# A change to a kernel

A Trainium2 kernel in raw Bass. Each change is traced through the code before it is run; then its result is given, and at the end why.

## The inputs

From the reference program:

~~~python
kernel_name = 'mk_seq_postln_d1_jaxref_r4_feef26'
_drawn_inputs = setup_inputs
def setup_inputs(seed: int=0):
    np.random.seed(seed)
    _w = jnp.asarray
    def _L0_attn_setup():
        import jax, jax.numpy as jnp
        import numpy as np
        B, N, C = (8, 1024, 256)
        key = jax.random.key(seed)
        k1, k2, k3 = jax.random.split(key, 3)
        x = jax.random.normal(k1, (B, N, C), dtype=jnp.float32)
        w_qkv = jax.random.normal(k2, (3 * C, C), dtype=jnp.float32) * C ** (-0.5)
        w_conv1 = jax.random.normal(k3, (C,), dtype=jnp.float32) * C ** (-0.5)
        return {'x': x, 'w_qkv': w_qkv, 'w_conv1': w_conv1}
    _L0_attn_in = _L0_attn_setup()
    def _L0_ffn_setup():
        import jax, jax.numpy as jnp
        import numpy as np
        D = 256
        H = 192
        E = 8
        K = 2
        NS = 2
        ROUTE_SCALE = 1.0
        def _gated_mlp(x, w1, w2):
            h = x @ w1.T
            y, g = jnp.split(h, 2, axis=-1)
            return y * jax.nn.silu(g) @ w2.T
        key = jax.random.key(seed)
        ks = jax.random.split(key, 6)
        s = 0.02
        return {'x': jax.random.normal(ks[0], (2, 256, D), jnp.float32), 'gate_w': jax.random.normal(ks[1], (E, D), jnp.float32) * s, 'W1': jax.random.normal(ks[2], (E, 2 * H, D), jnp.float32) * s, 'W2': jax.random.normal(ks[3], (E, D, H), jnp.float32) * s, 'Ws1': jax.random.normal(ks[4], (2 * NS * H, D), jnp.float32) * s, 'Ws2': jax.random.normal(ks[5], (D, NS * H), jnp.float32) * s}
    _L0_ffn_in = _L0_ffn_setup()
    _d = {'L0_attn_x': _L0_attn_in['x'], 'L0_attn_w_qkv': _L0_attn_in['w_qkv'], 'L0_attn_w_conv1': _L0_attn_in['w_conv1'], 'L0_ffn_gate_w': _L0_ffn_in['gate_w'], 'L0_ffn_W1': _L0_ffn_in['W1'], 'L0_ffn_W2': _L0_ffn_in['W2'], 'L0_ffn_Ws1': _L0_ffn_in['Ws1'], 'L0_ffn_Ws2': _L0_ffn_in['Ws2']}
    _x0 = _d['L0_attn_x']
    _d['L0_attn_x'] = jax.random.normal(jax.random.fold_in(jax.random.key(seed), 1), (2, 2048, 256), dtype=_x0.dtype)
    del _x0
    return _d
def setup_inputs(seed=0):
    import zlib
    import numpy as np
    out = dict(_drawn_inputs(seed))
    spreads = {}
    factors = {'L0_ffn_gate_w': 8.0,
     'L0_ffn_W1': 8.0,
     'L0_ffn_W2': 8.0,
     'L0_ffn_Ws1': 2.875,
     'L0_ffn_Ws2': 2.794}
    for name, (base, spread) in spreads.items():
        noise = np.random.default_rng([zlib.crc32(name.encode()), seed]).standard_normal(out[name].shape)
        drawn = base * np.exp(spread * noise) if base else spread * noise
        out[name] = jnp.asarray(drawn.astype(out[name].dtype))
    for name, factor in factors.items():
        out[name] = (out[name] * factor).astype(out[name].dtype)
    return out
~~~

## The kernel

This version passes the check below. Parts that the changes do not touch are left out, as marked.

~~~python
from contextlib import ExitStack
import numpy as np
import concourse.bass as bass
import concourse.mybir as mybir
F32 = mybir.dt.float32
F32R = mybir.dt.float32r
I32 = mybir.dt.int32
BF16 = mybir.dt.bfloat16
ALU = mybir.AluOpType
ACT = mybir.ActivationFunctionType
AX = mybir.AxisListType
RMAX = bass.bass_isa.ReduceOp.max
RADD = bass.bass_isa.ReduceOp.add
P = 128
B, N, C = 2, 2048, 256
TB = N // P
NT = B * TB
KC = C // P
E, K, H = 8, 2, 192
F = 2 * H
HS = 384
MC = HS // P
G = 4
GT = G * P
NG = NT // G
NP = NG // 2
EPS = 1e-5
NEAREST = 1.5 * 2.0 ** 23
SCALE = float(C) ** -0.5
CAP = B * N + P
BLOCKS = (K * B * N + E * (P - 1)) // P
NBK = -(-BLOCKS // 4) * 4
PAIRS = NBK // 2
IDLE = NBK - K * B * N // P
ROWS = E * CAP + IDLE * P
CX = C + 2 + E
DUMMY = K * B * N
OUTS = DUMMY + NBK * P
HR = H - P
RING = 1536
FULL = 16
FULL_AFTER = 3
PHASES = NG - FULL_AFTER + 3
# ... lines 44 to 54 stand in the diff
    return 16 * sum(width(i) for i in range(j % 4, j + 1, 4))
def post_norm_layer(nc, x, w_qkv, w_kv_t, w_conv, gate_t, w1_t, w2_t, ws1_t, ws2_t, out):
    rows_in = nc.dram_tensor("rows_in", [ROWS, CX], F32, kind="Internal").ap()
    rows_out = nc.dram_tensor("rows_out", [OUTS, C], F32, kind="Internal").ap()
    with ExitStack() as ctx:
        def sb(name, shape, dt=F32):
            return ctx.enter_context(nc.sbuf_tensor(name, shape, dt))
        def sem(name):
            return ctx.enter_context(nc.semaphore(name))
        def pair(name):
            return [sem(f"{name}_even"), sem(f"{name}_odd")]
        xs = sb("xs", [P, NT, C])
        w1hi, w1lo = (sb(f"w1{n}", [P, E, KC, F], F32R) for n in ("hi", "lo"))
        w2hi, w2lo = (sb(f"w2{n}", [P, E, C], F32R) for n in ("hi", "lo"))
        w2rhi, w2rlo = (sb(f"w2r{n}", [P, E, C], F32R) for n in ("hi", "lo"))
        ws1hi, ws1lo = (sb(f"ws1{n}", [P, KC, 2 * HS], F32R) for n in ("hi", "lo"))
        ws2hi, ws2lo = (sb(f"ws2{n}", [P, MC, C], F32R) for n in ("hi", "lo"))
        x2 = [sb(f"x2_{n}", [P, G, CX]) for n in range(2)]
        xthi, xtlo = (sb(f"xt{n}", [P, KC, GT], F32R) for n in ("hi", "lo"))
        hthi, htlo = (sb(f"ht{n}", [P, MC, GT], F32R) for n in ("hi", "lo"))
        mix = sb("mix", [P, 4, GT])
        stage = sb("stage", [P, 2, 3072])
        ones = sb("ones", [P, P])
        ident = sb("ident", [P, P])
        gatef = sb("gatef", [P, KC, E])
        gate = sb("gate", [P, KC, 2, E], F32R)
        wcol = sb("wcol", [P, KC])
        epst = sb("epst", [P, 1])
        tok = sb("tok", [P, B, TB])
        tok2 = sb("tok2", [P, B, TB])
        lv = sb("lv", [P, B, TB])
        att = sb("att", [P, C])
        small = sb("small", [P, B, 8])
        bst = sb("bst", [P, G, 6])
        mv = sb("mv", [P, NT, 2])
        rstd = sb("rstd", [P, NT])
        minus = sb("minus", [P, NT])
        row0 = sb("row0", [P, C])
        junk = sb("junk", [P, 2, C])
        sums1 = sb("sums1", [P, C])
        rowsum = sb("rowsum", [P, NT])
# ... lines 96 to 143 left out
        brow = sb("brow", [1, NBK], I32)
        bexpf = sb("bexpf", [P, NBK])
        pack = sb("pack", [1, NBK // 4])
        packed = sb("packed", [1, NBK // 4], I32)
        bank = ctx.enter_context(nc.psum_tensor("bank", [P, 8, 512], F32))
        banks = [bank[:, n] for n in range(8)]
        wq = mix[:, 0, :].rearrange("p (k c) -> p k c", k=KC)
        wv = mix[:, 1, :].rearrange("p (k c) -> p k c", k=KC)
        wkt = mix[:, 2, :].rearrange("p (k c) -> p k c", k=KC)
        sg = [mix[:, n, :] for n in range(2)]
        prod = [mix[:, 2 + n, :] for n in range(2)]
        first = x2[0][:, 0, 0:C]
        wide = [x2[n][:, 1, 0:C] for n in range(B)]
        tall = [x2[0][:, 2, 0:C], junk[:, 0, :]]
        grow = [mix[:, 0, n * C:(n + 1) * C] for n in range(B)]
        tri = sums1[:, 0:P]
        prow = [mix[:, 3, 0:C], sums1[:]]
        work = stage[:].rearrange("p h f -> p (h f)")
        xq = [work[:, n * 4 * CX:(n + 1) * 4 * CX].rearrange("p (b c) -> p b c", b=4) for n in range(2)]
        at_sg = 2 * 4 * CX
        at_prod = at_sg + 2 * 2 * H
        at_y = at_prod + 2 * 4 * P
        bsg = [work[:, at_sg + n * 2 * H:at_sg + (n + 1) * 2 * H].rearrange("p (b f) -> p b f", b=2) for n in range(2)]
        bprod = [work[:, at_prod + n * 4 * P:at_prod + (n + 1) * 4 * P].rearrange("p (b f) -> p b f", b=2)
                 for n in range(2)]
        ring = [work[:, n * RING:(n + 1) * RING] for n in range(3)]
        padded = work[:, 3 * RING:3 * RING + B * TB * 32].rearrange("p (b t m) -> p b t m", b=B, m=32)
        wvt = work[:, 3 * RING + B * TB * 32:4 * RING].rearrange("p (k c) -> p k c", k=KC)
        agent = padded[:, :, :, 0]
        by = [work[:, at_y + n * 2 * C:at_y + (n + 1) * 2 * C] for n in range(4)]
        xthif, xtlof = (w[:].rearrange("p k t -> p (k t)") for w in (xthi, xtlo))
        hthif, htlof = (w[:].rearrange("p m t -> p (m t)") for w in (hthi, htlo))
        bxhi, bxlo = ([w[:, n * 2 * C:(n + 1) * 2 * C] for n in range(2)] for w in (xthif, xtlof))
        bhhi = [hthif[:, n * 4 * P:(n + 1) * 4 * P].rearrange("p (b k t) -> p b k t", b=2, k=2) for n in range(2)]
        bhlo = [htlof[:, n * 2 * P:(n + 1) * 2 * P].rearrange("p (b t) -> p b t", b=2) for n in range(2)]
        ln2 = [ln2t[:, n] for n in range(5)]
        spare_mix = mix[:].rearrange("p n t -> p (n t)").rearrange("p (k j c) -> p k j c", k=K, c=C)
        def last_results(n, k):
            tiles = slice(2 * (n % 2), 2 * (n % 2) + 2)
            return x2[k][:, tiles, 0:C] if n < 2 else spare_mix[:, k, tiles]
        tokf = tok[:].rearrange("p b t -> p (b t)")
        bank_x, bank_h = banks[0:2], [bank[:, 2 + 2 * n:4 + 2 * n] for n in range(2)]
        bank_t, bank_y = banks[6], banks[7]
        bank_last = banks[0]
        s_x = [sem(f"x_loaded{n}") for n in range(NG)]
        s_wq, s_wk, s_wv, s_wvt, s_gate = (sem(f"{n}_loaded") for n in ("wq", "wk", "wv", "wv_t", "gate"))
        s_raw = [sem(f"raw_loaded{n}") for n in range(10)]
        s_whi, s_wlo, s_ghi, s_glo = sem("weights_hi"), sem("weights_lo"), sem("gate_hi"), sem("gate_lo")
        s_mem, s_zero, s_set = sem("cleared"), sem("padding_cleared"), sem("constants")
        s_pad = sem("padding_written")
        s_a, s_apsum = sem("conv_spread"), sem("agent_row")
        s_dve, s_pe, s_act = ([sem(f"att{b}_{n}") for b in range(B)] for n in ("vector", "tensor", "scalar"))
        s_dot = sem("token_dots")
        s_tsh, s_tex, s_trc, s_tok = (sem(f"token_{n}") for n in ("shift", "exp", "reciprocal", "softmax"))
        s_add, s_nm, s_sq = sem("att_added"), sem("ln1_mean"), sem("ln1_squares")
        s_row0, s_row1 = sem("value_row0"), sem("value_row1")
        s_first = [sem(f"first_tiles_{n}") for n in ("scalar", "vector")]
        s_x2, s_xtp, s_xhi, s_xt = sem("x2"), sem("x2t_psum"), sem("x2t_hi"), sem("x2t")
        s_rs, s_vareps = sem("ln1_rstd"), sem("ln1_var_eps")
        s_lg, s_m = sem("logits"), sem("chosen")
        s_pos, s_slot, s_sc = sem("positions"), sem("slots"), pair("scattered")
        s_lsum, s_top8, s_idx, s_sel, s_place, s_tmp = (
            sem(f"route_{n}") for n in ("logits", "top8", "index", "masks", "places", "terms"))
        s_newton = [sem(f"ln1_newton{n}") for n in range(4)]
        s_h, s_sg, s_pr = sem("hidden_psum"), sem("silu"), sem("product")
        s_hhi, s_ht = sem("hidden_hi"), sem("hidden")
        s_z = [sem(f"shared_psum{u}") for u in range(2)]
        s_zev = [sem(f"shared_added{u}") for u in range(2)]
        s_tb, s_tbl, s_pack = sem("table_steps"), sem("block_table"), sem("experts_packed")
        s_entry, s_table = sem("block_entries"), sem("table_psum")
        s_ends = sem("ends_of_regions")
        s_same, s_row, s_to = sem("second_choices"), sem("block_rows"), sem("block_places")
        s_ld = [sem(f"rows_loaded{n}") for n in range(4)]
        s_bxp, s_bxhi, s_bx = sem("rows_t_psum"), sem("rows_t_hi"), sem("rows_t")
        s_bh, s_bsg, s_bpr = sem("expert_hidden"), sem("expert_silu"), sem("expert_product")
        s_bhp, s_bhhi, s_bht = sem("expert_ht_psum"), sem("expert_ht_hi"), sem("expert_ht")
        s_by, s_byev = sem("expert_out"), sem("expert_row")
        s_st = [sem(f"rows_stored{n}") for n in range(4)]
        s_below, s_tanh, s_weight = sem("logits_below"), sem("tanh"), sem("row_weights")
        s_soft = [sem(f"row_{n}") for n in ("denominators", "reciprocals", "exps", "sums", "shares", "seconds")]
        s_got = [sem(f"results_added{q}") for q in range(NG - 2)]
        s_last_in = [[sem(f"last_results{n}_{k}") for k in range(K)] for n in range(4)]
        s_last_x = [sem(f"last_added{k}") for k in range(K)]
        s_bst, s_var, s_std = sem("ln2_sums"), sem("ln2_stats"), sem("ln2_std")
        s_vare, s_rough, s_last = sem("ln2_var_eps"), sem("ln2_rough"), sem("last_tiles_ready")
        s_n = [sem(f"ln2_newton{n}") for n in range(3)]
        s_r = [sem(f"ln2_root{n}") for n in range(3)]
        s_fine, s_centre = sem("ln2_rstd"), sem("last_centred")
        s_shift = sem("ln2_shift")
        s_fin, s_out, s_tick = sem("ln2_ready"), sem("out_stored"), sem("wait_taken")
        block = ctx.enter_context(nc.Block())
        DVE = ["g_row", "g", "max", "rcp", "col", "lmax", "mrow", "neg", "prcp", "s_row", "s"]
        PE = ["g", "g_spread", "logits", "col", "r", "lmax_t", "lmax_b", "psum", "s_spread", "value"]
        SCALAR = ["exp", "p"]
        def dve(name):
            return 1 + DVE.index(name)
        def pe_at(name):
            return 1 + PE.index(name)
        def act_at(name):
            return 1 + SCALAR.index(name)
        LN_AHEAD = 2
        EARLY = 10
        DOTS = ([("agent", 0, t) for t in range(TB)] + [("agent", 1, t) for t in range(EARLY)]
                + [("logit", 0, t) for t in range(TB)] + [("agent", 1, t) for t in range(EARLY, TB)]
                + [("logit", 1, t) for t in range(TB)])
        def dot_at(kind, b, t):
            return 1 + DOTS.index((kind, b, t))
        token_bank, max_bank, sum_bank = (banks[5], banks[3]), (banks[6], banks[3]), (banks[7], banks[3])
        NEWTONS = [(0, 2 * G), (2 * G, 4 * G), (4 * G, 6 * G), (6 * G, 7 * G), (7 * G, NT)]
        MEASURED = {19: (0, 0), 20: (0, 1), 21: (1, 0), 22: (1, 1), 24: (2, 0), 25: (2, 1), 27: (3, 0), 28: (3, 1),
                    31: (4, 0), 32: (4, 1), 36: (5, 0)}
        SCALED = {24: 0, 30: 1}
        FINISHED = {25: (0, 0), 26: (0, 1), 27: (1, 0), 28: (1, 1), 31: (2, 0), 32: (2, 1), 33: (3, 0)}
        STATS = [(q, h) for q in range(NG) for h in range(2)]
        def newton_of(t):
            return [n for n, (first, last) in enumerate(NEWTONS) if first <= t < last][0]
        def stat_at(q, h):
            return 1 + STATS.index((q, h))
        SPANS = [slice(0, FULL), slice(FULL, NBK)]
        def spread(n, k):
            at, size = n * F, SPANS[n].stop - SPANS[n].start
            return banks[3][:, at + k * size:at + (k + 1) * size]
        def hidden(g, m):
            return MC * g + m
        def buf(g, m):
            return hidden(g, m) % 2
        def result_bank(j):
            return bank_last if j == PAIRS - 1 else bank_y
        def pairs(step):
            for j in range(PAIRS + 2):
                step(j, lambda d, j=j: j + d if 0 <= j + d < PAIRS else None)
        def parts(s1, s2, a, b, r):
            return ([s1[:].rearrange("p k f -> p (k f)"), s2[:].rearrange("p m c -> p (m c)")]
                    + [a[:, 2 * n:2 * n + 2].rearrange("p e k f -> p (e k f)") for n in range(4)]
                    + [w[:, 4 * n:4 * n + 4].rearrange("p e c -> p (e c)") for w in (b, r) for n in range(2)])
        HI = parts(ws1hi, ws2hi, w1hi, w2hi, w2rhi)
        LO = parts(ws1lo, ws2lo, w1lo, w2lo, w2rlo)
        PIECES = len(HI)
        DMAS = [1, 1, 2, 2, 2, 2, 1, 1, 2, 2]
        RAW = [ring[n % 3][:, 0:HI[n].shape[1]] for n in range(PIECES)]
        @block.sync
        def _(sp):
            def load_x(q):
                b, t = q * G // TB, q * G % TB
                sp.dma_start(xs[:, q * G:(q + 1) * G, :],
                             x[b].rearrange("(p j) c -> p j c", j=TB)[:, t:t + G, :]).then_inc(s_x[q], 16)
            def room_for(n):
                if n >= 3:
                    sp.wait_ge(s_wlo, n - 2)
            sp.dma_start(wq, w_qkv[0:C].rearrange("(k p) c -> p k c", p=P)).then_inc(s_wq, 16)
            sp.dma_start(wcol[:], w_conv).then_inc(s_wq, 16)
            for q in range(NP):
                load_x(q)
            sp.dma_start(wkt, w_kv_t[:, 0:C].rearrange("(k p) c -> p k c", p=P)).then_inc(s_wk, 16)
            sp.dma_start(wv, w_qkv[2 * C:3 * C].rearrange("(k p) c -> p k c", p=P)).then_inc(s_wv, 16)
            for q in range(NP, NG):
                load_x(q)
            sp.dma_start(RAW[0].rearrange("p (k f) -> p k f", k=KC),
                         ws1_t.rearrange("(k p) f -> p k f", p=P)).then_inc(s_raw[0], 16)
            sp.dma_start(gatef[:], gate_t.rearrange("(k p) e -> p k e", p=P)).then_inc(s_gate, 16)
            sp.dma_start(RAW[1].rearrange("p (m c) -> p m c", m=MC),
                         ws2_t.rearrange("(m p) c -> p m c", p=P)).then_inc(s_raw[1], 16)
            sp.dma_start(wvt, w_kv_t[:, C:2 * C].rearrange("(k p) c -> p k c", p=P)).then_inc(s_wvt, 16)
            for n in range(4):
                room_for(2 + n)
                for e in range(2):
                    sp.dma_start(RAW[2 + n].rearrange("p (e k f) -> p e k f", e=2, k=KC)[:, e],
                                 w1_t[2 * n + e].rearrange("(k p) f -> p k f", p=P)).then_inc(s_raw[2 + n], 16)
            for n in range(2):
                room_for(6 + n)
                sp.dma_start(RAW[6 + n].rearrange("p (e c) -> p e c", e=4),
                             w2_t[4 * n:4 * n + 4, 0:P].rearrange("e p c -> p e c")).then_inc(s_raw[6 + n], 16)
# ... lines 316 to 323 left out
            def load_rows(j):
# ... lines 325 to 327 left out
                for b in range(2 * j, 2 * j + width(j)):
                    r = sp.value_load(brow[0:1, b:b + 1], min_val=0, max_val=ROWS - P)
                    sp.dma_start(xq[j // 2 % 2][:, b % 4], rows_in[bass.ds(r, P), :]).then_inc(s_ld[j % 4], 16)
# ... lines 331 to 338 left out
            for j in range(4, FULL // 2):
                load_rows(j)
                for e in range((j - 4) * share_of, (j - 3) * share_of):
                    r = sp.value_load(zrow[0:1, e:e + 1], min_val=0, max_val=ROWS - P)
                    sp.dma_start(rows_in[bass.ds(r, P), :], clear[:]).then_inc(s_pad, 16)
# ... lines 344 to 347 left out
            for j in range(FULL // 2, PAIRS):
# ... lines 349 to 370 left out
            load_last(3, PAIRS)
# ... lines 372 to 379 left out
        def _(pool):
# ... lines 381 to 412 left out
            def low(n):
                pool.wait_ge(s_whi, n + 1)
                size = HI[n].shape[1]
                width = size if n < 6 else 2 * P
                for at in (slice(c, c + width) for c in range(0, size, width)):
                    ins = pool.tensor_tensor(LO[n][:, at], RAW[n][:, at], HI[n][:, at].bitcast(F32), ALU.subtract)
                ins.then_inc(s_wlo, 1)
# ... lines 420 to 438 left out
            token_shift(1)
            low(3)
            low(4)
            rough_rstd(0)
            pool.wait_ge(s_first[1], 2)
            token_softmax(1)
            low(5)
            rough_rstd(1)
            pool.wait_ge(s_rs, 4)
            for q in range(NG):
                pool.wait_ge(s_slot, q + 1)
                for t in range(G):
                    if t == 2 and 0 < q < NG - 2:
                        rough_rstd(q + 2)
                    for k in range(K):
                        pool.indirect_dma_start(
                            rows_in[0:E * CAP, :], bass.IndirectOffsetOnAxis(slot[:, q * G + t, k:k + 1], 0),
                            x2[q % 2][:, t, :], None).then_inc(s_sc[q % 2], 16)
                if q == 0:
                    rough_rstd(2)
                elif q < 5:
                    low(5 + q)
            results = rows_out[0:DUMMY].rearrange("(k b p j) c -> k b p j c", k=K, b=B, p=P)
            def add_results(q, k):
                if k:
                    pool.wait_ge(s_got[q], 16)
                pool.dma_start(xs[:, q * G:(q + 1) * G, :], results[k, q * G // TB][:, q * G % TB:q * G % TB + G],
                               accum_op=ALU.add).then_inc(s_got[q], 16)
            def rough_rstd2(n):
                first, last = NEWTONS[n]
                tiles = slice(first, last)
                pool.wait_ge(s_var, stat_at(last // G - 1, 1))
                pool.tensor_scalar(ln2[0][:, tiles], mv[:, tiles, 1], EPS, None, ALU.add).then_inc(s_vare, 1)
                pool.wait_ge(s_vare, n + 1)
                pool.tensor_tensor(ln2[1][:, tiles], ln2[0][:, tiles], half[:, 0:last - first], ALU.pow).then_inc(s_rough, 1)
            ADDS = {12: (0, 0), 13: (1, 0), 14: (0, 1), 16: (1, 1), 17: (2, 0), 19: (2, 1), 20: (3, 0), 22: (3, 1), 24: (4, 0),
                    26: (4, 1), 28: (5, 0), 30: (5, 1)}
            ROUGH = {21: 0, 27: 1}
            for j in range(PAIRS):
                if j % 2 == 0:
# ... lines 479 to 486 stand in the diff
                if j in ADDS:
                    q, k = ADDS[j]
                    if k == 0:
                        for n in range(4):
                            pool.wait_ge(s_st[n], stored(n, closed_pairs(max(q + 1, FULL_AFTER - 1))))
                        for u in range(2):
                            pool.wait_ge(s_zev[u], q + 1)
                    add_results(q, k)
        @block.scalar
        def _(act):
            def high(n):
                act.wait_ge(s_raw[n], 16 * DMAS[n])
                act.activation(HI[n], RAW[n], ACT.Copy).then_inc(s_whi, 1)
            def token_exp(b):
                act.wait_ge(s_tsh, b + 1)
                act.activation(tok[:, b, :], tok2[:, b, :], ACT.Exp).then_inc(s_tex, 1)
            def channel_exp(b):
                act.wait_ge(s_dve[b], dve("max"))
                if b:
                    act.wait_ge(s_pe[0], pe_at("col"))
                act.activation(att[:], banks[4][:, 0:C], ACT.Exp, bias=small[:, b, 0:1],
                               accum_out=small[:, b, 1:2]).then_inc(s_act[b], 1)
            def value_exp(b):
                act.wait_ge(s_dve[b], dve("neg"))
                act.activation(agent[:, b, :], lv[:, b, :], ACT.Exp, bias=small[:, b, 5:6],
                               accum_out=small[:, b, 6:7]).then_inc(s_act[b], 1)
            def statistics(g, parts=1):
                size = G // parts
                for part in range(parts):
                    tiles = slice(g * G + part * size, g * G + (part + 1) * size)
                    act.wait_ge(s_add, tiles.stop)
                    act.activation(nmean[:, tiles], rowsum[:, tiles], ACT.Copy, scale=-1.0 / C).then_inc(s_nm, 1)
                    act.wait_ge(s_nm, part + 1 if g == 0 else g + 2)
                    for t in range(tiles.start, tiles.stop):
                        if t >= 2:
                            act.wait_ge(s_sq, t - 1)
                        act.activation(squares[:, t % 2], xs[:, t, :], ACT.Square, bias=nmean[:, t:t + 1],
                                       accum_out=square[:, t:t + 1]).then_inc(s_sq, 1)
            token_exp(0)
            channel_exp(0)
            high(0)
            act.wait_ge(s_gate, 16)
            act.activation(gate[:, :, 0, :], gatef[:], ACT.Copy).then_inc(s_ghi, 1)
# ... lines 530 to 538 left out
            def normalise(g):
# ... lines 540 to 543 left out
                for t in range(G):
                    tile = g * G + t
                    ins = act.activation(x2[g % 2][:, t, 0:C], xs[:, tile, :], ACT.Identity,
                                         bias=minus[:, tile:tile + 1], scale=rstd[:, tile:tile + 1])
                ins.then_inc(s_x2, 1)
            def rows_hi(g):
                for k in range(KC):
                    act.wait_ge(s_xtp, KC * g + k + 1)
                    act.activation(xthi[:, k, :], banks[k][:], ACT.Copy).then_inc(s_xhi, 1)
# ... lines 553 to 555 left out
            def hidden_hi(g, m):
                act.wait_ge(s_pr, hidden(g, m) + 1)
                act.activation(hthi[:, m, :], prod[buf(g, m)], ACT.Copy).then_inc(s_hhi, 1)
            def block_hi(j):
                act.wait_ge(s_bxp, j + 1)
                act.activation(bxhi[j % 2][:, 0:C * width(j)], bank_x[j % 2][:, 0:C * width(j)], ACT.Copy).then_inc(s_bxhi, 1)
# ... lines 562 to 570 left out
            for g in range(NG):
# ... lines 572 to 576 left out
                if g != 1 and g + 1 < NG:
                    normalise(g + 1)
                hidden_hi(g, 1)
                if g == 1:
                    normalise(2)
                silu(g, 2)
                hidden_hi(g, 2)
                if g + 1 < NG:
                    rows_hi(g + 1)
                else:
                    block_hi(0)
                    block_hi(1)
                if g == 0:
                    value_exp(1)
                    act.preload_act_table(ACT.Silu)
                if g == 1:
                    act.wait_ge(s_pe[1], pe_at("value"))
                    act.activation(att[:], banks[3][:, 0:C], ACT.Copy).then_inc(s_row1, 1)
                if g + LN_AHEAD < NG:
                    statistics(g + LN_AHEAD)
            def finish_tiles(tiles):
                act.wait_ge(s_shift, newton_of(tiles[0]) + 1)
                for t in tiles:
                    ins = act.activation(xs[:, t, :], xs[:, t, :], ACT.Identity, bias=ln2[4][:, t:t + 1],
                                         scale=ln2[3][:, t:t + 1])
                ins.then_inc(s_fin, 1)
            def halves(q, h):
                return range(q * G + 2 * h, q * G + 2 * h + 2)
            def step(i, at):
                if (j := at(1)) is not None and j > 1:
                    block_hi(j)
                if (j := at(0)) is not None:
                    act.wait_ge(s_bh, j + 1)
                    act.activation(bsg[j % 2][:, 0:width(j)], bank_h[j % 2][:, 0:width(j), H:F], ACT.Silu).then_inc(s_bsg, 1)
                if (j := at(-1)) is not None:
                    act.wait_ge(s_bhp, j + 1)
                    act.activation(bhhi[j % 2].rearrange("p b k t -> p (b k t)")[:, 0:C * width(j)],
                                   bank_t[:, 0:C * width(j)], ACT.Copy).then_inc(s_bhhi, 1)
                if (j := at(0)) is not None and j % 2 == 0:
                    act.wait_ge(s_below, j // 2 + 1)
                    act.activation(tanh[:], below[:], ACT.Tanh, scale=0.5).then_inc(s_tanh, 1)
# ... lines 618 to 632 stand in the diff
            def deviations(n):
                first, last = NEWTONS[n]
                act.wait_ge(s_var, max(stat_at(t // G, t % G // 2) for t in range(first, last)))
                act.activation(ln2[0][:, first:last], mv[:, first:last, 1], ACT.Sqrt, bias=epst[:], scale=0.25).then_inc(s_std, 1)
            def finish(q):
                for h in range(2):
                    finish_tiles(halves(q, h))
            finish_tiles(halves(3, 1))
            deviations(2)
            finish(4)
            deviations(3)
            finish(5)
            finish(6)
            deviations(4)
            act.activation(ln2[4][:, NT - G:NT - G + 1], mv[:, NT - G, 0:1], ACT.Copy, scale=-1.0).then_inc(s_centre, 1)
            act.wait_ge(s_centre, 1)
            act.activation(xs[:, NT - G, :], xs[:, NT - G, :], ACT.Identity,
                           bias=ln2[4][:, NT - G:NT - G + 1]).then_inc(s_centre, 1)
            act.wait_ge(s_centre, 2)
            act.wait_ge(s_fine, len(NEWTONS))
            act.activation(xs[:, NT - G, :], xs[:, NT - G, :], ACT.Copy, scale=ln2[3][:, NT - G:NT - G + 1]).then_inc(s_fin, 1)
        @block.tensor
        def _(pe):
            pe.wait_ge(s_wq, 32)
            pe.wait_ge(s_a, 1)
            for k in range(KC):
                mm = pe.matmul(banks[0][:, 0:C], first[:, k * P:(k + 1) * P], wq[:, k, :],
                               start=(k == 0), stop=(k == KC - 1))
            mm.then_inc(s_apsum, 1)
            def weighted_sum(bank, b, tiles, kind=None):
                for t in tiles:
                    if kind:
                        pe.wait_ge(s_dot, dot_at(kind, b, t))
                    q = slice(t % 4 * 32, t % 4 * 32 + 32)
                    mm = pe.matmul(bank[q, 0:C], padded[:, b, t, :], xs[:, b * TB + t, :], start=(t < 4),
                                   stop=(t >= TB - 4))
                return mm
            def rows_to_columns(at, rows):
                for k in range(KC):
                    mm = pe.matmul(at[:, k * P:(k + 1) * P], rows[:, k * P:(k + 1) * P], ones[:], start=True, stop=True)
                return mm
            def with_matrix(row, spread, matrix):
                for k in range(KC):
                    mm = pe.matmul(row, spread[:, k * P:(k + 1) * P], matrix[:, k, :], start=(k == 0), stop=(k == KC - 1))
                return mm
# ... lines 678 to 683 left out
            def token_column(b):
                pe.wait_ge(s_act[b], act_at("exp"))
                for k in range(KC):
                    mm = pe.matmul(banks[3][:, k * P:(k + 1) * P], att[0:1, k * P:(k + 1) * P], ones[0:1, :],
                                   start=True, stop=True)
                mm.then_inc(s_pe[b], 1)
# ... lines 690 to 738 left out
            def first_transposes():
                for t in range(G):
                    pe.wait_ge(s_first[t // 2], t % 2 + 1)
                    for k in range(KC):
                        mm = pe.transpose(banks[k][:, t * P:(t + 1) * P], x2[0][:, t, k * P:(k + 1) * P], ident[:])
                        if t == G - 1:
                            mm.then_inc(s_xtp, 1)
            def transposes(g):
                pe.wait_ge(s_x2, g)
                for k in range(KC):
                    for t in range(G):
                        mm = pe.transpose(banks[k][:, t * P:(t + 1) * P], x2[g % 2][:, t, k * P:(k + 1) * P], ident[:])
                    mm.then_inc(s_xtp, 1)
            def logits_of(g):
# ... lines 753 to 755 left out
                for t in range(G):
                    steps = [(xt, k) for xt in (xthi, xtlo) for k in range(KC)]
                    for a, (xt, k) in enumerate(steps):
                        mm = pe.matmul(banks[2][:, t * 2 * E:(t + 1) * 2 * E], xt[:, k, t * P:(t + 1) * P],
                                       gate[:, k].rearrange("p h e -> p (h e)"),
                                       start=(a == 0), stop=(a == len(steps) - 1))
                mm.then_inc(s_lg, 1)
            def first_layer(g, m):
# ... lines 764 to 767 left out
                for h, (o, bank) in enumerate (((m * P, banks[4 + 2 * buf(g, m)]), (HS + m * P, banks[5 + 2 * buf(g, m)]))):
# ... lines 769 to 771 left out
                    for a, (w, xt, k) in enumerate(steps):
                        mm = pe.matmul(bank[:], w[:, k, o:o + P], xt[:, k, :],
                                       start=(a == 0), stop=(a == len(steps) - 1))
                mm.then_inc(s_h, 1)
            def places(g):
# ... lines 777 to 779 left out
                for d in range(1, G + 1):
                    mm = pe.matmul(at[:, d * E:], onesb[:], chosen[:, 0:(G + 1 - d) * E], start=False, stop=(d == G))
                if g == NG - 1:
                    for t in range(2):
                        mm = pe.matmul(banks[2][:, 64 + (G + 1) * E:64 + (G + 2) * E], onesb[:],
                                       chosen[:, t * E:(t + 1) * E], start=(t == 0), stop=(t == 1))
                mm.then_inc(s_pos, 1)
            def second_layer(g, t, chunks):
                bank = banks[4 + 2 * buf(g, 1) + t // 2]
                for m in chunks:
                    steps = [(hthi, ws2hi), (htlo, ws2hi), (hthi, ws2lo)]
                    for a, (ht, w) in enumerate(steps):
                        mm = pe.matmul(bank[:, (t % 2) * C:(t % 2 + 1) * C], ht[:, m, t * P:(t + 1) * P],
                                       w[:, m, :], start=(t % 2 == 0 and m == 0 and a == 0),
                                       stop=(m == MC - 1 and a == len(steps) - 1), skip_group_check=True)
                return mm
            def spread_table(n):
                pe.wait_ge(s_entry, n + 1)
                for k in range(2):
                    mm = pe.matmul(spread(n, k), entry[:, k:k + 1].broadcast_to([P, P]), ident[:, SPANS[n]], start=True,
                                   stop=True, skip_group_check=True)
                mm.then_inc(s_table, 1)
# ... lines 802 to 842 left out
            def block_transposes(j):
                pe.wait_ge(s_ld[j % 4], loaded(j))
                for b in range(width(j)):
                    for k in range(KC):
                        mm = pe.transpose(bank_x[j % 2][:, (2 * b + k) * P:(2 * b + k + 1) * P],
                                          xq[j // 2 % 2][:, (2 * j + b) % 4, k * P:(k + 1) * P], ident[:])
                mm.then_inc(s_bxp, 1)
            first_transposes()
            warm(8, banks[4])
            token_row(1)
            warm(12, banks[4])
            for g in range(NG):
                group(g)
            pe.wait_ge(s_wlo, PIECES)
            pe.wait_ge(s_slot, NG)
            def step(i, at):
                if (j := at(1)) is not None and j > 1:
                    block_transposes(j)
                if (j := at(0)) is not None:
                    if j % 2 == 0 and j:
                        if 2 * j == FULL:
                            pe.wait_ge(s_pack, 2)
                        load_experts(j // 2)
                    if j == 2:
                        spread_table(1)
                    if j == 1:
                        for u in range(2):
                            pe.wait_ge(s_zev[u], NG)
                    pe.wait_ge(s_bx, j + 1)
                    steps = [(bx, w, k) for bx, w in ((bxhi, w1hi), (bxlo, w1hi), (bxhi, w1lo)) for k in range(KC)]
                    for b in range(width(j)):
                        e = ids[2 * j + b]
                        for a, (bx, w, k) in enumerate(steps):
                            mm = pe.matmul(bank_h[j % 2][:, b, 0:F], bx[j % 2][:, (2 * b + k) * P:(2 * b + k + 1) * P],
                                           w[:, bass.ds(e, 1), k, :], start=(a == 0), stop=(a == len(steps) - 1))
                    mm.then_inc(s_bh, 1)
                if (j := at(-1)) is not None:
                    pe.wait_ge(s_bpr, j + 1)
                    if j >= 1:
                        pe.wait_ge(s_bht, j)
                    for b in range(width(j)):
                        for k in range(2):
                            mm = pe.transpose(bank_t[:, (2 * b + k) * P:(2 * b + k + 1) * P],
                                              bprod[j % 2][:, b, k * P:(k + 1) * P], ident[:])
                    mm.then_inc(s_bhp, 1)
# ... lines 888 to 894 stand in the diff
                        steps = [(first, w2hi), (bhlo[j % 2][:, b, :], w2hi), (first, w2lo), (second, w2rhi),
                                 (second, w2rlo)]
# ... lines 897 to 903 stand in the diff
            vec.wait_ge(s_wq, 32)
            vec.wait_ge(s_mem, 1)
            for k in range(KC):
                ins = vec.tensor_scalar(first[:, k * P:(k + 1) * P], ones[:], wcol[:, k:k + 1], None, ALU.mult)
            ins.then_inc(s_a, 1)
            def dots(row, dst, kind, b, tiles):
                for t in tiles:
                    tile = b * TB + t
                    vec.wait_ge(s_x[tile // G], 16)
                    nth = dot_at(kind, b, t)
                    if nth > 2:
                        vec.wait_ge(s_dot, nth - 2)
                    vec.tensor_tensor_reduce(junk[:, nth % 2, :], xs[:, tile, :], row, 1.0, 0.0, ALU.mult, ALU.add,
                                             dst[:, b, t:t + 1]).then_inc(s_dot, 1)
            def agents(b, tiles):
                dots(banks[0][:, 0:C], agent, "agent", b, tiles)
            def token_logits(b, tiles):
                vec.wait_ge(s_pe[b], pe_at("r"))
                dots(token_bank[b][:, 0:C], lv, "logit", b, tiles)
            def sums_row(b):
                vec.wait_ge(s_pe[b], pe_at("g"))
                vec.tensor_scalar(grow[b], banks[1 + b][:, 0:C], SCALE, None, ALU.mult).then_inc(s_dve[b], 1)
            def sums_spread(b):
                vec.wait_ge(s_pe[b], pe_at("g_spread"))
                vec.tensor_copy(wide[b], banks[3][:, 0:C]).then_inc(s_dve[b], 1)
            def channel_max(b):
                vec.wait_ge(s_pe[b], pe_at("logits"))
                vec.tensor_reduce(small[:, b, 0:1], banks[4][:, 0:C], AX.X, ALU.max, negate=True).then_inc(s_dve[b], 1)
            def channel_sum(b):
                vec.wait_ge(s_act[b], act_at("exp"))
                vec.reciprocal(small[:, b, 1:2], small[:, b, 1:2]).then_inc(s_dve[b], 1)
            def channel_spread(b):
                vec.wait_ge(s_pe[b], pe_at("col"))
                vec.wait_ge(s_dve[b], dve("rcp"))
                vec.tensor_scalar(wide[b], banks[3][:, 0:C], small[:, b, 1:2], None, ALU.mult).then_inc(s_dve[b], 1)
            def lane_max(b):
                vec.wait_ge(s_dot, dot_at("logit", b, TB - 1))
                vec.tensor_reduce(small[:, b, 2:3], lv[:, b, :], AX.X, ALU.max).then_inc(s_dve[b], 1)
            def token_max(b):
                vec.wait_ge(s_pe[b], pe_at("lmax_t"))
                vec.tensor_reduce(small[0:1, b, 3:4], max_bank[b][0:1, C:C + P], AX.X, ALU.max,
# ... lines 945 to 1020 left out
            def rows_lo(g):
                for k in range(KC):
                    vec.wait_ge(s_xhi, KC * g + k + 1)
                    ins = vec.tensor_tensor(xtlo[:, k, :], banks[k][:], xthi[:, k, :].bitcast(F32), ALU.subtract)
                ins.then_inc(s_xt, 1)
            def route(g):
# ... lines 1027 to 1032 left out
                for t in range(G):
                    ins = vec.max(row[:, t, C + 2:CX], logits[:, t, :])
                ins.then_inc(s_top8, 1)
                vec.wait_ge(s_top8, g + 1)
                vec.sem_inc(s_tick, 1)
                for t in range(G):
                    ins = vec.max_index(i8[:, t, :], row[:, t, C + 2:CX], logits[:, t, :])
                ins.then_inc(s_idx, 1)
                vec.tensor_scalar(row[:, :, C:C + 1], token[:, g * G:(g + 1) * G].unsqueeze(2), 0.0, None, ALU.add)
                vec.wait_ge(s_idx, g + 1)
                for k in range(K):
                    ins = vec.tensor_tensor(sel[:, k], eota[:].unsqueeze(1).broadcast_to([P, G, E]),
                                            i8[:, :, k:k + 1].broadcast_to([P, G, E]), ALU.is_equal)
                ins.then_inc(s_sel, 1)
# ... lines 1047 to 1050 left out
            def slots(g):
# ... lines 1052 to 1055 left out
                for k in range(K):
                    ins = vec.tensor_tensor(sel[:, k], sel[:, k], slotf[:], ALU.mult)
                ins.then_inc(s_tmp, 1)
# ... lines 1059 to 1062 left out
                for k in range(K):
                    with nc.allow_low_precision(reason="row numbers below 2**24: exact"):
                        ins = vec.tensor_reduce(slot[:, g * G:(g + 1) * G, k:k + 1], sel[:, k], AX.X, ALU.add)
                ins.then_inc(s_slot, 1)
            steps = [0]
            def table(ins):
                steps[0] += 1
                ins.then_inc(s_tb, 1)
# ... lines 1071 to 1141 left out
            def block_lo(j):
                vec.wait_ge(s_bxhi, j + 1)
                at = slice(0, C * width(j))
                vec.tensor_tensor(bxlo[j % 2][:, at], bank_x[j % 2][:, at], bxhi[j % 2][:, at].bitcast(F32),
                                  ALU.subtract).then_inc(s_bx, 1)
            def tables(g):
# ... lines 1148 to 1151 left out
                elif g == FULL_AFTER:
                    full_blocks()
                elif g > FULL_AFTER:
# ... lines 1155 to 1165 left out
            def group(g):
# ... lines 1167 to 1188 left out
                elif g > 1 and after < NG:
# ... lines 1190 to 1254 left out
            def step(i, at):
# ... lines 1256 to 1260 left out
                if (j := at(0)) is not None:
                    vec.wait_ge(s_bsg, j + 1)
                    used = slice(0, width(j))
                    vec.tensor_tensor(bprod[j % 2][:, used, 0:H], bank_h[j % 2][:, used, 0:H], bsg[j % 2][:, used],
                                      ALU.mult).then_inc(s_bpr, 1)
                    if j % 2 and j < PAIRS - 1:
# ... lines 1267 to 1269 left out
                if (j := at(-1)) is not None:
                    split = bank_t.rearrange("p (b k t) -> p b k t", b=2, k=2)
                    vec.wait_ge(s_bhhi, j + 1)
                    used = slice(0, width(j))
# ... lines 1274 to 1277 left out
                if i == PAIRS - 1:
# ... lines 1279 to 1285 left out
            def statistics(q, h):
# ... lines 1287 to 1297 left out
                for t in range(2):
                    ins = vec.bn_stats(bst[:, at + t, :], xs[:, q * G + 2 * h + t, :])
                ins.then_inc(s_bst, 1)
                vec.wait_ge(s_bst, stat_at(q, h))
                for t in range(2):
                    ins = vec.bn_aggr(mv[:, q * G + 2 * h + t, :], bst[:, at + t, :])
                ins.then_inc(s_var, 1)
# ... lines 1305 to 1330 left out
            def finish(n, tiles):
                vec.wait_ge(s_fine, n + 1)
                for t in tiles:
                    ins = vec.tensor_scalar(xs[:, t, :], xs[:, t, :], mv[:, t, 0:1], ln2[3][:, t:t + 1], ALU.subtract, ALU.mult)
                ins.then_inc(s_last, 1)
            pairs(step)
# ... lines 1337 to 1368 left out
~~~

## The check

Each version is built for the chip and then run in the instruction-level simulator with its race detector on. The run must end, and the outputs must be finite and agree with the reference within bounds. A version can fail by a data race, a semaphore race, a deadlock, NaN or inf, wrong values, a read of memory that it has not written, or a refusal by the build. The simulator fills memory that was never written with NaN and refuses most reads of bytes that still belong to an earlier tile.

## Change 1, to the kernel above

~~~diff
--- before.py
+++ after.py
@@ -44,11 +44,14 @@
 SEGS = PHASES * E
 HIDDEN = 2
 HALF = NG - 0.5
+BY_BLOCK = PAIRS - 8
 assert FULL * P <= K * FULL_AFTER * GT - E * (P - 1) and FULL % 4 == 0
 def closed_pairs(groups):
     return -(-((K * int(groups * GT) + E * (P - 1)) // P) // 2)
 def width(j):
     return 2 if 2 * j + 1 < BLOCKS else 1
+def results_signalled(pairs):
+    return pairs + sum(width(j) - 1 for j in range(BY_BLOCK, pairs))
 def stored(n, pairs):
     return 16 * sum(width(j) for j in range(n, pairs, 4))
 def loaded(j):
@@ -479,8 +482,11 @@
                     pool.wait_ge(s_to, j // 2 + 1)
                 if j in ROUGH:
                     rough_rstd2(ROUGH[j])
-                pool.wait_ge(s_byev, j + 1)
+                if j < BY_BLOCK:
+                    pool.wait_ge(s_byev, results_signalled(j + 1))
                 for b in range(width(j)):
+                    if j >= BY_BLOCK:
+                        pool.wait_ge(s_byev, results_signalled(j) + b + 1)
                     pool.indirect_dma_start(
                         rows_out[:, :], bass.IndirectOffsetOnAxis(place[:, 2 * j + b:2 * j + b + 1], 0),
                         by[j % 4][:, b * C:(b + 1) * C], None).then_inc(s_st[j % 4], 16)
@@ -618,15 +624,21 @@
                 if i == PAIRS:
                     act.preload_act_table(ACT.Sqrt)
                 if (j := at(-2)) is not None:
-                    act.wait_ge(s_by, j + 1)
+                    if j < BY_BLOCK:
+                        act.wait_ge(s_by, results_signalled(j + 1))
                     if j >= 4:
                         act.wait_ge(s_st[j % 4], stored(j % 4, j))
                     act.wait_ge(s_weight, j // 2 + 1)
                     for b in range(width(j)):
+                        if j >= BY_BLOCK:
+                            act.wait_ge(s_by, results_signalled(j) + b + 1)
                         at_w = 2 * (j % 2) + b
                         ins = act.activation(by[j % 4][:, b * C:(b + 1) * C], result_bank(j)[:, b * C:(b + 1) * C], ACT.Copy,
                                              scale=weight[:, j // 2 % 2, at_w:at_w + 1])
-                    ins.then_inc(s_byev, 1)
+                        if j >= BY_BLOCK:
+                            ins.then_inc(s_byev, 1)
+                    if j < BY_BLOCK:
+                        ins.then_inc(s_byev, 1)
                 if i in FINISHED:
                     finish_tiles(halves(*FINISHED[i]))
             pairs(step)
@@ -888,7 +900,7 @@
                 if (j := at(-2)) is not None:
                     pe.wait_ge(s_bht, j + 1)
                     if 1 <= j < PAIRS - 1:
-                        pe.wait_ge(s_byev, j)
+                        pe.wait_ge(s_byev, results_signalled(j))
                     for b in range(width(j)):
                         e = ids.pop(2 * j + b)
                         first, second = bhhi[j % 2][:, b, 0, :], bhhi[j % 2][:, b, 1, :]
@@ -897,7 +909,10 @@
                         for a, (ht, w) in enumerate(steps):
                             mm = pe.matmul(result_bank(j)[:, b * C:(b + 1) * C], ht, w[:, bass.ds(e, 1), :],
                                            start=(a == 0), stop=(a == len(steps) - 1))
-                    mm.then_inc(s_by, 1)
+                        if j >= BY_BLOCK:
+                            mm.then_inc(s_by, 1)
+                    if j < BY_BLOCK:
+                        mm.then_inc(s_by, 1)
             pairs(step)
         @block.vector
         def _(vec):
~~~

### Trace

1. The hunks, in order.
   - Constants: `BY_BLOCK = PAIRS - 8` and `results_signalled(pairs)` are new.
   - Pool: the single `s_byev` wait per pair becomes one wait per block for `j >= BY_BLOCK`, ahead of each scatter from `by[j % 4]`.
   - Scalar, `at(-2)`: the `s_by` wait and `s_byev` increment become per block for `j >= BY_BLOCK`. This touches `result_bank(j)`, `by` and `weight`.
   - Tensor, the reuse wait: `s_byev` is compared with `results_signalled(j)`.
   - Tensor, the results: `s_by` is incremented after each block's matmuls for `j >= BY_BLOCK`.

2. Constants. `BLOCKS = (8192 + 8*127) // 128 = 9208 // 128 = 71`, so `NBK = 72` and `PAIRS = 36`. `BY_BLOCK` is therefore 28. `width(j)` is 2 for `j` up to 34. At `j = 35`, `2*35 + 1 = 71` is not below 71, so the width is 1. The function gives:
   - `results_signalled(28)` = 28
   - `results_signalled(29)` = 30
   - `results_signalled(34)` = 40
   - `results_signalled(35)` = 42
   - `results_signalled(36)` = 43, since the last pair adds `width - 1 = 0`

   `BY_BLOCK` is defined before the function, and `width` is looked up only at the call.

3. Do the increments match these numbers? The tensor engine raises `s_by` once for each of pairs 0 to 27, which makes 28. It then raises it twice for each of pairs 28 to 34, reaching 42, and once for pair 35, reaching 43. The scalar engine raises `s_byev` in the same pattern. Both `ins` and `mm` are the last instruction of their block when `.then_inc` is applied. The totals agree.

4. Pool waits. At `j = 0` the wait is `results_signalled(1) = 1`, as before. At `j = 27` it is 28. At `j = 28` block 0 waits for 28 + 0 + 1 = 29 and block 1 for 30. At `j = 35` the only block waits for 43. Each value is reached by exactly the activation that wrote `by[j % 4][:, b * C:(b + 1) * C]`, so each scatter reads finished bytes.

5. Reuse of `by`. `act.wait_ge(s_st[j % 4], stored(j % 4, j))` still stands ahead of the block loop. For `j = 32` it is `16 * 2 * 8 = 256`, the increments of pairs 0, 4, ..., 28. Both scatters of pair 28 are included, so splitting the wait on the producer leaves the write after read closed.

6. Could the new waits deadlock? For pair 28 the tensor engine first needs `s_byev >= 28`, supplied by pair 27. It then issues block 0 and raises `s_by` to 29. It does not wait before block 1 and raises the semaphore to 30. The scalar engine waits for 29, copies, waits for 30, and copies. For pair 29 the tensor engine needs 30, which both copies of pair 28 supply. No printed wait forms a cycle.

7. Semaphore ownership. In the printed lines `s_by` is incremented only from the tensor queue and `s_byev` only from the scalar queue. Both engines complete their own compute instructions in order, so a count names one particular instruction. Whether any left-out line also waits on `s_byev` with a count in whole pairs cannot be seen, and nothing here rests on it.

8. PSUM. `result_bank(j)` returns `bank_y`, which is `banks[7]`, for every `j` but 35. One bank is 512 fp32. Block 0 goes to `[:, 0:256]` and block 1 to `[:, 256:512]` of the same 2 KiB bank, on all 128 partitions and so in all four quadrants.

9. What ordered the two engines there before? `mm.then_inc(s_by, 1)` stood after the block loop, so the scalar engine read bank 7 only after both blocks' matmuls were complete. The next pair's first matmul waited on `s_byev` until both copies were done. The bank thus had one user at a time.

10. The same after the change, at pair 28:
    - Tensor: five matmuls (`w2hi` twice, `w2lo`, `w2rhi`, `w2rlo`) into `bank_y[:, 0:256]`, with `s_by` going to 29.
    - Tensor: immediately afterwards, five matmuls into `bank_y[:, 256:512]`, with `s_by` going to 30. Between the groups stands `e = ids.pop(2 * j + b)`, with no wait.
    - Scalar: `act.wait_ge(s_by, results_signalled(j) + b + 1)` passes at 29. Then `act.activation(by[...][:, 0:256], result_bank(j)[:, 0:256], ACT.Copy, ...)` reads bank 7.

    The scalar read needs only 29, and the tensor writes of block 1 need nothing from the scalar engine. They are unordered, in one bank and the same quadrants.

11. Do disjoint columns save it? The PSUM page of the Trainium skill says not: a TensorE write and a ScalarE read on the same bank and quadrant at once raise `PSUM_COLLISION`, even at disjoint columns, and colliding reads mostly return wrong data. Guarding must be by bank and quadrant rather than by address.

12. Does another line close the window? `s_st` and `s_weight` only delay the scalar engine; they do not make it follow block 1. The reuse wait `pe.wait_ge(s_byev, results_signalled(j))` covers pairs before `j`, not block 0 of the same pair. `s_bht` is met before either block. The overlap is also likely in time, since block 1 starts right behind block 0. Pairs 28 to 34 give seven such chances.

13. `start=True` for block 1 clears the `has_written` bits of the whole bank, block 0's included. Block 0's accumulation has ended and its data is not cleared, so the values themselves survive. This is not a separate fault.

14. Pair 35 uses `bank_last = banks[0]` with one block, so no second group shares its bank. All new waits are on engines that already take waits, and no operand changed shape or memory, which leaves nothing new for the build to refuse.

15. Weighing. Counts, scatter ordering and buffer reuse hold, and no deadlock appears. The fault is in bank 7 from pair 28 on: the scalar copy of block 0 and the matmuls of block 1 have no ordering. The forecast is a PSUM bank conflict between the tensor and scalar engines, reported as a data race. The remaining doubt is whether the detector judges by bank or only by overlapping bytes; by bytes alone, the printed lines would pass.

Verdict before the run: it fails with a data race (chance of passing: 23 in 100).

### Result

The version failed with a data race.

~~~text
PsumBankConflict: PSUM bank conflict (core 0): Activation READ(bank) and the earlier PE WRITE(bank) both use PSUM bank 7, partitions 0-31, and nothing orders them: the earlier instruction is PE instruction #1970 and engine Activation is only synchronized with PE instructions through #1965.
Prior Instruction I-7134 :  PE Matmult out=[dt.float32@bank_set+3840:[[4096, 128], [1, 256]]] in=[dt.float32r@w2rlo_set:R[PE_tmp_7132][[2048, 128], [1, 256]], dt.float32r@hthi_set+384:[[1536, 128], [1, 128]]] start_tensor_calc=False stop_tensor_calc=True tile_size=(128, 128) tile_position=(0, 0)  update:S[expert_out]++1
Current Instruction I-2644 : ACT Activation wait:S[expert_out]>=29 out=[dt.float32@stage_set+3920:[[6144, 128], [1, 256]]] in=[dt.float32@bank_set+3584:[[4096, 128], [1, 256]], 0, dt.float32@weight_set:[[8, 128], [1, 1]], 0] func=ActivationFunctionType.Copy  update:S[expert_row]++1
~~~

## Trying a fix

Step 10 found it. PE #1970 is pair 28's last block-1 matmul, at `bank_set+3840`; the Activation reads `bank_set+3584` after `expert_out>=29`, covering PE only through #1965. A repair can order block 1's bank-7 writes after block 0's copy, keeping both signals.

~~~diff
--- before.py
+++ after.py
@@ -903,4 +903,6 @@
                         pe.wait_ge(s_byev, results_signalled(j))
                     for b in range(width(j)):
+                        if b and j >= BY_BLOCK:
+                            pe.wait_ge(s_byev, results_signalled(j) + b)
                         e = ids.pop(2 * j + b)
                         first, second = bhhi[j % 2][:, b, 0, :], bhhi[j % 2][:, b, 1, :]
~~~

Block 1's matmuls now wait for block 0's copy: 29 at pair 28, 41 at pair 34. That copy needs only block 0's result, earlier scatters and weights, so no printed wait forms a cycle. The existing wait still protects the next pair. Remaining risks are a left-out wait still counting `s_byev` in whole pairs, or a left-out producer of `s_weight` needing later tensor work; both seem unlikely. Chance of passing: 83 in 100.

The patched version passed the check.

The run confirms that ordering block 1's matmuls after block 0's copy clears the conflict, and it met no failure from left-out waits; a chip did not run the patched version. The patch cures the fault and keeps both per-block signals, but gives up the overlap of that copy with block 1's matmuls. The forecast's "needs only block 0's result, earlier scatters and weights" is too narrow: the copy also stands behind earlier ACT work, such as the `s_below` wait. The printed lines show no other place to mend.

## Why change 1 failed

The rule that decides the case, in the Trainium skill's PSUM page, is that two engines must not use one bank and quadrant unordered, even at different columns. Before the change, one `s_by` increment after both blocks held ACT's copies back until PE had finished with the bank, and the `s_byev` wait held the next pair's matmuls back until both copies were done.

On a chip, not run, an overlap in time would raise `PSUM_COLLISION` and mostly return wrong data to the colliding read.

The trace in hindsight. The forecast before the run was right. Steps 10 and 11 decided it, and both hold. Step 15's doubt is settled: the checker judges by bank, since the two accesses touch disjoint columns. Step 7 noted that left-out waits on `s_byev` could not be seen; the patched version keeps the same counts and passed, so none of them made it fail. Step 12's "likely in time" is an estimate that the message does not measure.

To carry over. When a completion signal is split from per pair to per block, check whether the blocks share a PSUM bank and quadrant. Disjoint columns do not let one engine read while TensorE writes the next block. Order the two accesses: the next block's matmuls wait for the copy of the block before, or the copy waits for those matmuls, as before the change. Otherwise give each block in flight its own bank, or its own quadrants of one, with a wait before each reuse.
